# FFN weight preparation at start-up reworked: split transposes and copies, earlier low-part flag, first chunk's activations moved forward

A Trainium2 kernel in raw Bass, reviewed for correctness before it was run.

## The reference

~~~python
import numpy as np
import jax
import jax.numpy as jnp
def _softmax(x, axis=-1):
    return jax.nn.softmax(x, axis=axis)
def _gelu(x):
    return jax.nn.gelu(x, approximate=True)
def _silu(x):
    return jax.nn.silu(x)
def _sigmoid(x):
    return jax.nn.sigmoid(x)
def _layernorm(x, axis=-1, eps=1e-05):
    m = jnp.mean(x, axis=axis, keepdims=True)
    v = jnp.var(x, axis=axis, keepdims=True)
    return (x - m) / jnp.sqrt(v + eps)
def _scatter_add(tgt, idx, src, axis=0):
    return tgt.at[idx].add(src)
def _segment_sum(src, seg, n):
    return jax.ops.segment_sum(src, seg, n)
kernel_name = 'mk_macaron_d1_jaxref_r8_d968ab'
def setup_inputs(seed: int=0):
    np.random.seed(seed)
    _w = jnp.asarray
    def _L0_attn_setup():
        import jax, jax.numpy as jnp
        import numpy as np
        D_MODEL = 128
        N_HEADS = 4
        N_KV_HEADS = 2
        HEAD_DIM = D_MODEL // N_HEADS
        N_REP = N_HEADS // N_KV_HEADS
        EPS_RMS = 1e-06
        EPS_NORM = 1e-12
        def _rmsnorm(x, w):
            var = jnp.mean(jnp.square(x), axis=-1, keepdims=True)
            return x * jax.lax.rsqrt(var + EPS_RMS) * w
        def _l2norm(x):
            n = jnp.sqrt(jnp.sum(jnp.square(x), axis=-1, keepdims=True))
            return x / jnp.maximum(n, EPS_NORM)
        key = jax.random.key(seed)
        ks = jax.random.split(key, 8)
        B, L = (2, 512)
        s = 0.02
        return {'x': jax.random.normal(ks[0], (B, L, D_MODEL), dtype=jnp.float32), 'norm_w': jnp.ones((D_MODEL,), dtype=jnp.float32), 'Wq': jax.random.normal(ks[1], (D_MODEL, N_HEADS * HEAD_DIM), dtype=jnp.float32) * s, 'Wk': jax.random.normal(ks[2], (D_MODEL, N_KV_HEADS * HEAD_DIM), dtype=jnp.float32) * s, 'Wv': jax.random.normal(ks[3], (D_MODEL, N_KV_HEADS * HEAD_DIM), dtype=jnp.float32) * s, 'Wo': jax.random.normal(ks[4], (N_HEADS * HEAD_DIM, D_MODEL), dtype=jnp.float32) * s, 'gate': jnp.asarray(0.1, dtype=jnp.float32), 'log_temperature': jnp.asarray(np.log(10.0), dtype=jnp.float32)}
    _L0_attn_in = _L0_attn_setup()
    def _L0_ffn_setup():
        import jax, jax.numpy as jnp
        import numpy as np
        DIM = 128
        HIDDEN = 384
        SCALE = 1.0 / 127.0
        def _dequant(w_int, dtype):
            return w_int.astype(dtype) * jnp.asarray(SCALE, dtype)
        key = jax.random.key(seed)
        k_x, k_g, k_u, k_d = jax.random.split(key, 4)
        x = jax.random.normal(k_x, (4, 256, DIM), dtype=jnp.float32)
        w_gate = jax.random.randint(k_g, (HIDDEN, DIM), -127, 128, dtype=jnp.int32)
        w_up = jax.random.randint(k_u, (HIDDEN, DIM), -127, 128, dtype=jnp.int32)
        w_down = jax.random.randint(k_d, (DIM, HIDDEN), -127, 128, dtype=jnp.int32)
        return {'x': x, 'w_gate': w_gate, 'w_up': w_up, 'w_down': w_down}
    _L0_ffn_in = _L0_ffn_setup()
    _d = {'L0_attn_x': _L0_attn_in['x'], 'L0_attn_norm_w': _L0_attn_in['norm_w'], 'L0_attn_Wq': _L0_attn_in['Wq'], 'L0_attn_Wk': _L0_attn_in['Wk'], 'L0_attn_Wv': _L0_attn_in['Wv'], 'L0_attn_Wo': _L0_attn_in['Wo'], 'L0_attn_gate': _L0_attn_in['gate'], 'L0_attn_log_temperature': _L0_attn_in['log_temperature'], 'L0_ffn_w_gate': _L0_ffn_in['w_gate'], 'L0_ffn_w_up': _L0_ffn_in['w_up'], 'L0_ffn_w_down': _L0_ffn_in['w_down']}
    _x0 = _d['L0_attn_x']
    _d['L0_attn_x'] = jax.random.normal(jax.random.fold_in(jax.random.key(seed), 1), (8, 1024, 128), dtype=_x0.dtype)
    del _x0
    return _d
def reference(L0_attn_x, L0_attn_norm_w, L0_attn_Wq, L0_attn_Wk, L0_attn_Wv, L0_attn_Wo, L0_attn_gate, L0_attn_log_temperature, L0_ffn_w_gate, L0_ffn_w_up, L0_ffn_w_down):
    def _L0_attn_ref(x, norm_w, Wq, Wk, Wv, Wo, gate, log_temperature):
        import jax, jax.numpy as jnp
        import numpy as np
        D_MODEL = 128
        N_HEADS = 4
        N_KV_HEADS = 2
        HEAD_DIM = D_MODEL // N_HEADS
        N_REP = N_HEADS // N_KV_HEADS
        EPS_RMS = 1e-06
        EPS_NORM = 1e-12
        def _rmsnorm(x, w):
            var = jnp.mean(jnp.square(x), axis=-1, keepdims=True)
            return x * jax.lax.rsqrt(var + EPS_RMS) * w
        def _l2norm(x):
            n = jnp.sqrt(jnp.sum(jnp.square(x), axis=-1, keepdims=True))
            return x / jnp.maximum(n, EPS_NORM)
        B, L, D = x.shape
        h = _rmsnorm(x, norm_w)
        q = (h @ Wq).reshape(B, L, N_HEADS, HEAD_DIM).transpose(0, 2, 1, 3)
        k = (h @ Wk).reshape(B, L, N_KV_HEADS, HEAD_DIM).transpose(0, 2, 1, 3)
        v = (h @ Wv).reshape(B, L, N_KV_HEADS, HEAD_DIM).transpose(0, 2, 1, 3)
        if N_REP > 1:
            k = jnp.repeat(k, N_REP, axis=1)
            v = jnp.repeat(v, N_REP, axis=1)
        q = _l2norm(q)
        k = _l2norm(k)
        scale = jnp.exp(log_temperature)
        attn = jnp.einsum('bhqd,bhkd->bhqk', q, k) * scale
        causal = jnp.tril(jnp.ones((L, L), dtype=bool))
        attn = jnp.where(causal, attn, -jnp.inf)
        attn = jax.nn.softmax(attn, axis=-1)
        out = jnp.einsum('bhqk,bhkd->bhqd', attn, v).transpose(0, 2, 1, 3).reshape(B, L, D)
        out = out @ Wo
        return x + gate * out
    def _L0_ffn_ref(x, w_gate, w_up, w_down):
        import jax, jax.numpy as jnp
        import numpy as np
        DIM = 128
        HIDDEN = 384
        SCALE = 1.0 / 127.0
        def _dequant(w_int, dtype):
            return w_int.astype(dtype) * jnp.asarray(SCALE, dtype)
        wg = _dequant(w_gate, x.dtype)
        wu = _dequant(w_up, x.dtype)
        wd = _dequant(w_down, x.dtype)
        gate = jnp.einsum('bsd,hd->bsh', x, wg)
        up = jnp.einsum('bsd,hd->bsh', x, wu)
        h = jax.nn.silu(gate) * up
        return jnp.einsum('bsh,dh->bsd', h, wd)
    x = L0_attn_x
    x = x + 0.5 * _L0_ffn_ref(_layernorm(x, axis=-1), L0_ffn_w_gate, L0_ffn_w_up, L0_ffn_w_down)
    x = x + _L0_attn_ref(_layernorm(x, axis=-1), L0_attn_norm_w, L0_attn_Wq, L0_attn_Wk, L0_attn_Wv, L0_attn_Wo, L0_attn_gate, L0_attn_log_temperature)
    x = x + 0.5 * _L0_ffn_ref(_layernorm(x, axis=-1), L0_ffn_w_gate, L0_ffn_w_up, L0_ffn_w_down)
    return x
_drawn_inputs = setup_inputs
def setup_inputs(seed=0):
    import zlib
    import numpy as np
    out = dict(_drawn_inputs(seed))
    spreads = {'L0_attn_norm_w': (1.0, 0.6)}
    factors = {'L0_attn_Wq': 64.0, 'L0_attn_Wk': 64.0, 'L0_attn_Wv': 64.0, 'L0_attn_Wo': 64.0}
    for name, (base, spread) in spreads.items():
        noise = np.random.default_rng([zlib.crc32(name.encode()), seed]).standard_normal(out[name].shape)
        drawn = base * np.exp(spread * noise) if base else spread * noise
        out[name] = jnp.asarray(drawn.astype(out[name].dtype))
    for name, factor in factors.items():
        out[name] = (out[name] * factor).astype(out[name].dtype)
    return out
~~~

## The kernel before

This version passed the check below.

Parts that the change does not touch are left out, as marked.

~~~python
import concourse.bass as bass
from concourse import mybir
from contextlib import ExitStack
dt = mybir.dt
ALU = mybir.AluOpType
ACT = mybir.ActivationFunctionType
AXX = mybir.AxisListType.X
def macaron_kernel(nc, x, norm_w, wq, wk, wv, wo, gate, log_temp, w_gate, w_up, w_down, out):
    f32, f16, bf16, i32 = dt.float32, dt.float16, dt.bfloat16, dt.int32
    P = 128
    B, L, D = x.shape
    HID = w_gate.shape[0]
    NJ = HID // P
    DQ, DK = wq.shape[1], wk.shape[1]
    HD = 32
    NH, NKV = DQ // HD, DK // HD
    NQK = NH + NKV
    TPC = 4
    CH = TPC * P
    NT = B * L // P
    NC = NT // TPC
    TPB = L // P
    QCS = L // CH
    LN_EPS, RMS_EPS, L2_MIN = 1e-5, 1e-6, 1e-12
    QSCALE = 64.0
    HOT = 32.0
    MASKED = -3e38
# ... lines 28 to 30 left out
    with ctx:
        def sb(name, shape, d=f32):
            return ctx.enter_context(nc.sbuf_tensor(name, shape, d))
        def sem(name):
            return ctx.enter_context(nc.semaphore(name))
        X = sb("X", [P, NT, D])
        ident16 = sb("ident16", [P, P], f16)
        ident32 = sb("ident32", [P, P])
        causal = sb("causal", [P, P], bf16)
        ones32 = sb("ones32", [P, HD])
# ... lines 41 to 44 left out
        nhalf = sb("nhalf", [P, TPC])
        w_int = sb("w_int", [P, 3 * NJ, P], i32)
        w_flt = sb("w_flt", [P, 3 * NJ, P])
        w_nat = sb("w_nat", [P, 2, 3 * NJ, P], f16)
        WT = sb("WT", [P, 2, 3 * NJ, P], f16)
        qkvo = sb("qkvo", [P, DQ + 2 * DK + D])
        QKVO = sb("QKVO", [P, 2, DQ + 2 * DK + D], f16)
        NQKV = DQ + 2 * DK
        normw = sb("normw", [P, 1])
        colmax = sb("colmax", [P, 4])
        m4 = sb("m4", [4, 4])
        pw = sb("pw", [P, 4])
        ipw = sb("ipw", [P, 4])
        lomax = sb("lomax", [P, 1])
        lo1 = sb("lo1", [1, 1])
        loflag = sb("loflag", [1, 1], i32)
        hotflag = sb("hotflag", [1, 1], i32)
        k_silu = sb("k_silu", [P, 1])
        k_isilu = sb("k_isilu", [P, 1])
        k_ffn = sb("k_ffn", [P, 1])
        k_lim = sb("k_lim", [P, 1])
        k_exp = sb("k_exp", [P, 1])
        k_wo = sb("k_wo", [P, 1])
        gate_t = sb("gate_t", [P, 1])
        lt_t = sb("lt_t", [P, 1])
        bns = sb("bns", [P, TPC, 6])
        MV = [sb(f"MV{i}", [P, TPC, 2]) for i in range(2)]
        RS = [sb(f"RS{i}", [P, TPC]) for i in range(2)]
        NM = [sb(f"NM{i}", [P, TPC]) for i in range(2)]
        NB = [sb(f"NB{i}", [P, TPC]) for i in range(2)]
        XN = [sb(f"XN{i}", [P, TPC, P]) for i in range(2)]
        XT = [sb(f"XT{i}", [P, 2, CH], f16) for i in range(2)]
        NW = 1
        WD = sb("WD", [P, NW, P])
        SG = sb("SG", [P, NJ, CH])
        H = [sb(f"H{i}", [P, NJ, CH]) for i in range(2)]
        HH = [sb(f"HH{i}", [P, NJ - NW, CH], f16) for i in range(2)]
        HL = [sb(f"HL{i}", [P, NJ - NW, CH], f16) for i in range(2)]
        AMV = [sb(f"AMV{i}", [P, TPC, 2]) for i in range(2)]
        AN = [sb(f"AN{i}", [P, TPC, P]) for i in range(2)]
        AS = [sb(f"AS{i}", [P, 2, TPC, P], f16) for i in range(2)]
        AXT = [sb(f"AXT{i}", [P, 2, CH], f16) for i in range(2)]
        rv = [sb(f"rv{i}", [P, TPC]) for i in range(2)]
        RMS = [sb(f"RMS{i}", [P, TPC]) for i in range(2)]
        A1 = [sb(f"A1{i}", [P, TPC]) for i in range(2)]
        B1 = [sb(f"B1{i}", [P, TPC]) for i in range(2)]
        SQ = sb("SQ", [P, TPC, NQK * HD])
        SS2 = sb("SS", [P, 2, TPC, NQK])
        R2 = sb("R", [P, 2, TPC, NQK])
        RT = sb("RT", [P, 2, TPC, NQK])
        SS = [SS2[:, i, :, :] for i in range(2)]
        R = [R2[:, i, :, :] for i in range(2)]
        QN = [sb(f"QN{i}", [P, TPC, NQK, HD]) for i in range(2)]
        ST = [sb(f"ST{i}", [P, NQK, TPC, 4, HD], f16) for i in range(2)]
        QKT = [sb(f"QKT{i}", [P, QCS, NQK, CH], f16) for i in range(2)]
        V = [sb(f"V{i}", [P, TPB, NQKV]) for i in range(2)]
        PT = [sb(f"PT{i}", [P, NH, CH]) for i in range(2)]
        PVS = sb("PVS", [P, 2, CH])
        RD = sb("RD", [P, CH])
        MX = sb("MX", [P, 2, TPC, NH])
        MN = sb("MN", [P, TPC, NH])
        bridge = sb("bridge", [P, 1])
        ON = sb("ON", [P, CH])
        OH = sb("OH", [P, CH], f16)
        OL = sb("OL", [P, CH], f16)
        ps = ctx.enter_context(nc.psum_tensor("ps", [P, 8, CH], f32))
        bank = [ps[:, 2 * i:2 * i + 2, :] for i in range(4)]
        G, U = ps[:, 0:NJ, :], ps[:, NJ:2 * NJ, :]
        XP = bank[3][:, 0, :]
        DN = bank[3][:, 1, :].rearrange("p (t d) -> p t d", t=TPC)
        SCORES = bank[0:2]
        PVD = bank[2][:, :, :]
        MB = [bank[3][:, i, :] for i in range(2)]
        w_bank = [bank[2][:, 0, :], bank[2][:, 1, :], bank[0][:, 1, :]]
        s_xin = [sem(f"s_xin{i}") for i in range(2)]
        (s_w, s_wo_in, s_one, s_wready, s_wprep, s_wt, s_wpe, s_kact, s_const) = [sem("s_" + n) for n in (
            "w", "wo_in", "one", "wready", "wprep", "wt", "wpe", "kact", "const")]
        (s_stat, s_rstd, s_xn, s_xp, s_xh, s_xl, s_gate, s_up, s_silu, s_h, s_hh, s_hl, s_dn,
         s_res, s_out, s_wd) = [sem("s_" + n) for n in (
            "stat", "rstd", "xn", "xp", "xh", "xl", "gate", "up", "silu", "h", "hh", "hl", "dn",
            "res", "out", "wd")]
        (a_stat, a_rstd, a_coef, a_xn, a_y, a_xh, a_xl, a_sq, a_ss, a_inv, a_qn, a_hi, a_h2, a_lo, a_full,
         a_free, a_cp, a_s, a_exp, a_pv, a_pvc, a_rd, a_on, a_oh, a_ol, a_mx, a_last) = [sem("a_" + n) for n in (
            "stat", "rstd", "coef", "xn", "y", "xh", "xl", "sq", "ss", "inv", "qn", "hi", "h2", "lo",
            "full", "free", "cp", "s", "exp", "pv", "pvc", "rd", "on", "oh", "ol", "mx", "last")]
        d_x, d_t, d_u = [[sem(f"{n}{i}") for i in range(2)] for n in ("d_x", "d_t", "d_u")]
        block = ctx.enter_context(nc.Block())
        def drive(eng, step, n, head, tail):
            for i in range(head):
                step(i, i)
            with eng.Fori(0, (n - head - tail) // 2) as it:
                for u in range(2):
                    step(head + u, it * 2 + (head + u))
            for i in range(n - tail, n):
                step(i, i)
        def pipeline(eng, ops, early=(), after={}):
            lo, hi = min(o for o, _ in ops), max(o for o, _ in ops)
            first = 2 - lo
            first += (NC - hi - first) % 2
            def step(k, c):
                for off, op in ops:
                    if 0 <= k + off < NC and (op, k + off) not in early:
                        op(k + off, c + off)
            for i in range(-hi, first):
                step(i, i)
            with eng.Fori(0, (NC - hi - first) // 2) as it:
                for u in range(2):
                    step(first + u, it * 2 + (first + u))
            for i in range(NC - hi, NC - lo):
                step(i, i)
                if i in after:
                    after[i]()
        def tiles(c):
            return X[:, bass.ds(c * TPC, TPC), :] if not isinstance(c, int) else \
                X[:, c * TPC:(c + 1) * TPC, :]
        def tile(c, t):
            if isinstance(c, int):
                return X[:, c * TPC + t, :]
            return X[:, bass.ds(c * TPC + t, 1), :].rearrange("p t d -> p (t d)")
        def o_norm(e, m, first=False):
            e.wait_ge(a_pvc, 2 * m + 2)
# ... lines 166 to 170 left out
        def o_hi(e, m):
            e.wait_ge(a_on, m + 1)
            e.activation(OH[:, :], ON[:, :], ACT.Copy).then_inc(a_oh, 1)
        def o_lo(e, m):
            e.wait_ge(a_oh, m + 1)
            e.tensor_tensor(OL[:, :], ON[:, :], OH[:, :], ALU.subtract).then_inc(a_ol, 1)
        def ffn_dve(e, ph, when=None, after={}):
            def stats(k, c):
# ... lines 179 to 191 left out
            def aggregate(k, c):
                for t in range(TPC):
                    i = e.bn_aggr(MV[k % 2][:, t, :], bns[:, t, :])
                i.then_inc(s_stat, 1)
            def x_lo(k, c):
                e.wait_ge(s_xh, c + NC * ph + 1)
                e.tensor_tensor(XT[k % 2][:, 1, :], XP, XT[k % 2][:, 0, :], ALU.subtract)\
                    .then_inc(s_xl, 1)
            def hidden(k, c):
# ... lines 201 to 207 left out
            def residual(k, c):
                e.wait_ge(s_dn, c + NC * ph + 1)
                e.scalar_tensor_tensor(tiles(c), DN, k_ffn[:, 0:1], tiles(c),
                                       ALU.mult, ALU.add).then_inc(s_res, 1)
            def last_o_norm(k, c):
                if ph and k == 0:
                    o_norm(e, 2 * B - 1)
            def last_wo_out(k, c):
                if ph and k == 0:
                    e.wait_ge(a_last, 1)
                    e.scalar_tensor_tensor(tiles(2 * B - 1), DN, k_wo[:, 0:1], tiles(2 * B - 1),
                                           ALU.mult, ALU.add).then_inc(a_last, 1)
            stages = (stats, sums_there, aggregate)
            early = [[(op, 0) for op in stages], [(op, 1) for op in stages]]
            if ph:
                early = [[(op, c) for c in range(4) for op in stages], [(x_lo, 0)]]
            if when is not None:
                for op, c in early[when]:
                    op(c, c)
                return
            early = sum(early, [])
            pipeline(e, [(0, hidden), (2, x_lo), (1, last_o_norm), (5, stats), (5, sums_there),
                         (0, last_wo_out), (-1, residual), (5, aggregate)],
                     early, after)
        def ffn_pool(e, ph, when=None, after={}):
            def rstd(k, c):
# ... lines 234 to 247 left out
            def h_lo(k, c):
                e.wait_ge(s_hh, c + NC * ph + 1)
                e.tensor_tensor(HL[k % 2][:, :, :], H[k % 2][:, NW:, :], HH[k % 2][:, :, :],
                                ALU.subtract).then_inc(s_hl, 1)
            early = [[(rstd, 0), (rstd, 1)]]
            if ph:
                early += [[(rstd, 2), (rstd, 3)]]
            if when is not None:
                for op, c in early[when]:
                    op(c, c)
                return
            pipeline(e, [(4, rstd), (0, h_lo)], sum(early, []), after)
        def ffn_act(e, ph, when=None, after={}):
            def normalise(k, c):
                g = c + NC * ph
                e.wait_ge(s_rstd, 4 * g + 4)
# ... lines 264 to 268 left out
                i.then_inc(s_xn, 1)
            def x_hi(k, c):
                g = c + NC * ph
                e.wait_ge(s_xp, g + 1)
                if k >= 2 or ph:
                    e.wait_ge(s_up, g - 1)
                e.activation(XT[k % 2][:, 0, :], XP, ACT.Copy).then_inc(s_xh, 1)
            def silu(k, c):
                g = c + NC * ph
                e.wait_ge(s_gate, g + 1)
                if k >= 1 or ph:
                    e.wait_ge(s_h, g)
                e.activation(SG[:, :, :], G, ACT.Silu, scale=k_silu[:, 0:1]).then_inc(s_silu, 1)
            def h_hi(k, c):
                e.wait_ge(s_h, c + NC * ph + 1)
                e.activation(HH[k % 2][:, :, :], H[k % 2][:, NW:, :], ACT.Copy).then_inc(s_hh, 1)
            def last_o_hi(k, c):
                if ph and k == 0:
                    o_hi(e, 2 * B - 1)
            early = [(normalise, 0)]
            if ph:
                early += [(normalise, 1), (x_hi, 0), (normalise, 2)]
            if when is not None:
                op, c = early[when]
                op(c, c)
                return
            pipeline(e, [(0, silu), (2, x_hi), (0, last_o_hi), (3, normalise), (0, h_hi)],
                     early, after)
        def ffn_pe(e, ph, low, when=None):
            def x_t(k, c):
                g = c + NC * ph
# ... lines 300 to 302 left out
                for t in range(TPC):
                    i = e.transpose(XP[:, t * P:(t + 1) * P], XN[k % 2][:, t, :], ident32[:, :])
                i.then_inc(s_xp, 1)
            def products(k, w, out):
                passes = [(0, 0), (0, 1)] + [(1, 0)] * low
                for j in range(NJ):
                    for a, (wp, xp) in enumerate(passes):
                        i = e.matmul(out[:, j, :], WT[:, wp, w * NJ + j, :], XT[k % 2][:, xp, :],
                                     start=a == 0, stop=a == len(passes) - 1)
                return i
            def gate_(k, c):
                g = c + NC * ph
                e.wait_ge(s_xl, g + 1)
                if k >= 1 or ph:
                    e.wait_ge(s_silu, g)
                if ph and k == 0:
                    e.wait_ge(a_exp, 2 * NG * B)
                products(k, 0, G).then_inc(s_gate, 1)
            def up(k, c):
                g = c + NC * ph
                if k >= 1 or ph:
                    e.wait_ge(s_h, g)
                if ph and k == 0:
                    e.wait_ge(a_pvc, 4 * B)
                products(k, 1, U).then_inc(s_up, 1)
            def down(k, c):
                g = c + NC * ph
                e.wait_ge(s_hl, g + 1)
                if k >= 1 or ph:
                    e.wait_ge(s_res, g)
                if ph == 0 and k == 0:
                    e.wait_ge(s_wd, 1)
                if ph and k == 0:
                    e.wait_ge(a_last, 2)
                passes = [(hp, wp, j) for hp, wp in [(0, 0), (1, 0)] + [(0, 1)] * low
                          for j in range(NW, NJ)]
                for a, (hp, wp, j) in enumerate(passes):
                    for t in range(TPC):
                        e.matmul(DN[:, t, :],
                                 (HH, HL)[hp][k % 2][:, j - NW, t * P:(t + 1) * P],
                                 WT[:, wp, 2 * NJ + j, :], start=a == 0 and t == 0,
                                 stop=False, skip_group_check=True)
                for j in range(NW):
                    for t in range(TPC):
                        i = e.matmul(DN[:, t, :], H[k % 2][:, j, t * P:(t + 1) * P], WD[:, j, :],
                                     start=False, stop=j == NW - 1, skip_group_check=True)
                i.then_inc(s_dn, 1)
            def last_wo(k, c):
                if ph and k == 0:
                    e.wait_ge(a_ol, 2 * B)
                    project(e, DN.rearrange("p t d -> p (t d)")).then_inc(a_last, 1)
            early = [(x_t, 0)]
            if ph:
                early += [(x_t, 1)]
            if when is not None:
                op, c = early[when]
                op(c, c)
                return
            pipeline(e, [(1, gate_), (-1, down), (1, up), (0, last_wo), (3, x_t)], early)
        def project(e, dst):
            for t in range(TPC):
                for a, (o_, wp) in enumerate([(OH, 0), (OL, 0), (OH, 1)]):
                    i_ = e.matmul(dst[:, t * P:(t + 1) * P], o_[:, t * P:(t + 1) * P],
                                  QKVO[:, wp, NQKV:], start=a == 0, stop=a == 2)
            return i_
        groups = [(qc, i) for qc in range(QCS) for i in range(TPC * (qc + 1))]
        NG = len(groups)
        G0 = TPC
        USES = {0: [("qkv", 0, 0), ("qkv", 0, 1)], 1: [("qkv", 1, 0), ("qkv", 1, 1)],
                3: [("wo", 1)], 8: [("rows", 0)], 10: [("wo", 0)], 11: [("rows", 1)]}
        MOVED = {0: [], 1: [], 3: USES[0], 4: USES[1]}
        FIRST = [("qkv", h, c) for h in range(2) for c in range(2)] + [("rows", 0)]
        LATE = [("rows", 1)]
        def row_uses(half):
            return [("m", half, h, t, kb) for h in range(NH) for t in range(TPC)
                    for kb in range(half + 1)]
        def bank_uses(shift):
            def planned(us):
                return [v for u in us
                        for v in ([u] if u[0] != "rows" else row_uses(u[1]) if shift else [])]
            def uses_in(k, g):
                us = MOVED.get(g, USES.get(g, [])) if k == 0 else USES.get(g, [])
                return planned([u for u in us if not (u[0] != "wo" and k == B - 1)
                                and not (u == ("wo", 1) and k == 0)])
            seq = [(None, u) for u in planned(FIRST) + planned(LATE)] + \
                  [(k, u) for k in range(B) for g in range(NG) for u in uses_in(k, g)]
            reads = {a_cp: 0, a_free: 0}
            USE = {}
# ... lines 391 to 395 left out
            PER = {a_cp: sum(u[0] == "qkv" for u in in_batch),
# ... lines 397 to 403 left out
            def await_read(e, k, b, u):
                n, s, v = USE[k, u]
                e.wait_ge(s, at_batch(s, k, b, v))
            return uses_in, await_full, await_read, seq, USE
        def width(g):
            qc, i = groups[g]
            return CH - max(0, i - TPC * qc) * P
        def att_pe(e, shift):
            uses_in, _, await_read, seq, USE = bank_uses(shift)
            def scores(k, b, g, hp):
                qc, i = groups[g]
                n = width(g)
                G = b * NG + g
# ... lines 417 to 430 left out
            def weigh(k, b, g):
                qc, i = groups[g]
                n = width(g)
                G = b * NG + g
# ... lines 435 to 513 left out
        def att_act(e, shift, first=None):
            _, await_full, await_read, _, _ = bank_uses(shift)
            def exps(k, b, g):
                n = width(g)
                G = b * NG + g
                for hp in range(2):
# ... lines 520 to 522 left out
                    e.activation(PT[g % 2][:, 2 * hp:2 * hp + 2, 0:n], SCORES[hp][:, :, 0:n], ACT.Exp,
                                 scale=k_exp[:, 0:1]).then_inc(a_exp, 1)
            def x_hi(m, half):
                e.wait_ge(a_xn, m + 1)
                if m is not half:
                    e.wait_ge(d_x[half], (m - half) * 8)
                e.activation(AS[half][:, 0, :, :], AN[half][:, :, :], ACT.Copy).then_inc(a_xh, 1)
            def qkv_out(kk, m, k, b, half):
                for c in range(2):
                    src = await_full(e, k, b, ("qkv", half, c))
                    t0 = half * TPC + 2 * c
                    e.activation(V[kk % 2][:, t0:t0 + 2, :], src.rearrange("p (t n) -> p t n", t=2),
                                 ACT.Copy).then_inc(a_cp, 1)
                await_read(e, k, b, ("qkv", half, 1))
                t0 = half * TPC
# ... lines 538 to 541 left out
            def stack_hi(m, half):
# ... lines 543 to 545 left out
                e.activation(ST[half][:, :, :, 0, :].rearrange("p h t d -> p t h d"),
                             QN[half][:, :, :, :], ACT.Copy).then_inc(a_hi, 1)
            def pv_out(m, G, first=False):
                e.wait_ge(a_pv, G)
                if not first:
                    e.wait_ge(a_on, m)
                for i in range(2):
                    e.activation(PVS[:, i, :], PVD[:, i, :], ACT.Copy).then_inc(a_pvc, 1)
            if first is not None:
                x_hi(first[1], first[1])
# ... lines 556 to 561 left out
            HEAD = {5: 0, 6: 1, 7: 2, 9: 3}
# ... lines 563 to 592 left out
        def att_pool(e, first=None):
            def rstds(m, half):
# ... lines 595 to 606 left out
                e.tensor_tensor(B1[half][:, :], rv[half][:, :], AMV[half][:, :, 0], ALU.mult).then_inc(a_coef, 1)
            def x_lo(m, half):
                e.wait_ge(a_xh, m + 1)
                e.tensor_tensor(AS[half][:, 1, :, :], AN[half][:, :, :], AS[half][:, 0, :, :],
                                ALU.subtract).then_inc(a_xl, 1)
            def stack_lo(m, half):
                e.wait_ge(a_hi, m + 1)
# ... lines 614 to 616 left out
                e.tensor_tensor(ST[half][:, NH:NQK, :, 1, :], qn[:, NH:NQK, :, :],
                                ST[half][:, NH:NQK, :, 0, :], ALU.subtract).then_inc(a_lo, 1)
            if first is not None:
                {"rstds": rstds, "x_lo": x_lo}[first[0]](first[1], first[1])
# ... lines 621 to 649 left out
        def att_dve(e, shift, first=None):
            _, await_full, await_read, _, _ = bank_uses(shift)
            def stats(m, c, half):
# ... lines 653 to 663 left out
                i.then_inc(a_stat, 1)
            def normalise(m, c, half):
                e.wait_ge(a_rstd, m + 1)
                if not (isinstance(m, int) and m < 2):
# ... lines 668 to 679 left out
            def sums(m, half):
                e.wait_ge(a_sq, m + 1)
                e.tensor_reduce(SS[half][:, :, :], SQ[:, :, :].rearrange("p t (h d) -> p t h d", d=HD),
                                AXX, ALU.add).then_inc(a_ss, 1)
                e.wait_ge(a_ss, 2 * m + 1)
                e.tensor_scalar(SS[half][:, :, :], SS[half][:, :, :], 1.0 / (QSCALE * QSCALE), k_lim[:, 0:1],
                                ALU.mult, ALU.max).then_inc(a_ss, 1)
            def norms(b):
                n = 10 * b
# ... lines 689 to 717 left out
            def rows(m, k, b, half):
                if not shift:
                    return
                for _, h, t, kb in [u[1:] for u in row_uses(half)]:
                    src = await_full(e, k, b, ("m", half, h, t, kb))
                    e.tensor_reduce(MX[:, kb, t, h:h + 1], src[:, 0:CH if kb < half else (t + 1) * P],
                                    AXX, ALU.max).then_inc(a_free, 1)
                await_read(e, k, b, ("m", half, NH - 1, TPC - 1, half))
                e.tensor_tensor(MN[:, :, :], MX[:, 0, :, :], MX[:, half, :, :], ALU.max)\
# ... lines 727 to 733 left out
            def wo_out(k, b, u, c):
                src = await_full(e, k, b, u).rearrange("p (t d) -> p t d", t=TPC)
                e.scalar_tensor_tensor(tiles(c), src, k_wo[:, 0:1], tiles(c), ALU.mult, ALU.add)\
                    .then_inc(a_free, 1)
# ... lines 738 to 803 left out
        def turn(e, shift):
# ... lines 805 to 811 left out
            def stack(m, heads, done):
                e.dma_start(QKT[m // QCS % 2][:, m % 2, 0:heads, :].rearrange("p h (t n) -> p (h t) n", n=P),
                            ST[m % 2][:, 0:heads, :, :, :].rearrange("p h t s d -> p (h t) (s d)"),
                            transpose=True).then_inc(done, 16)
            def qk(m):
                e.wait_ge(a_lo, m + 1)
# ... lines 818 to 834 left out
        def _(e):
            e.dma_start(X[:, 0:TPC, :], xt[:, 0:TPC, :]).then_inc(s_xin[0], 16)
            e.dma_start(w_int[:, 0:NJ, :], w_gate.rearrange("(j p) d -> p j d", p=P)).then_inc(s_w, 16)
            e.dma_start(w_int[:, NJ:2 * NJ, :], w_up.rearrange("(j p) d -> p j d", p=P))\
                .then_inc(s_w, 16)
            e.dma_start(w_int[:, 2 * NJ:3 * NJ, :], w_down.rearrange("d (j p) -> d j p", p=P))\
                .then_inc(s_w, 16)
            e.dma_start(X[:, TPC:2 * TPC, :], xt[:, TPC:2 * TPC, :]).then_inc(s_xin[1], 16)
            for c in range(2, NC):
                e.wait_ge(s_xin[c % 2], (c // 2) * 16)
                e.dma_start(X[:, c * TPC:(c + 1) * TPC, :], xt[:, c * TPC:(c + 1) * TPC, :])\
                    .then_inc(s_xin[c % 2], 16)
            e.wait_ge(s_wready, 2)
            by_heat(e, turn)
            for c in range(NC):
# ... lines 850 to 854 left out
        def _(e):
            e.memset(ident16[:, :], 0.0)
            e.memset(ident32[:, :], 0.0)
            e.memset(causal[:, :], 0.0)
            e.memset(ones32[:, :], 1.0)
# ... lines 860 to 866 left out
            e.wait_ge(s_const, 1)
            e.memset(ST[0][:, NH:NQK, :, 3, 0:2], 1.0)
            e.memset(ST[1][:, NH:NQK, :, 3, 0:2], 1.0)
            for m in (ident16, ident32):
                e.affine_select(out=m[:, :], in_=m[:, :], compare_op=ALU.not_equal, fill=1.0, base=0,
                                pattern=[[-1, P]], channel_multiplier=1)
            e.affine_select(out=causal[:, :], in_=causal[:, :], compare_op=ALU.is_ge, fill=MASKED,
                            base=0, pattern=[[1, P]], channel_multiplier=-1).then_inc(s_const, 1)
            ffn_pool(e, 0, 0)
            e.wait_ge(s_wt, 3)
            e.tensor_tensor(WD[:, :, :], WT[:, 0, 2 * NJ:2 * NJ + NW, :], WT[:, 1, 2 * NJ:2 * NJ + NW, :],
                            ALU.add).then_inc(s_wd, 1)
            ffn_pool(e, 0, None, {NC - 3: lambda: att_pool(e, ("rstds", 0)),
                               NC - 2: lambda: att_pool(e, ("rstds", 1)),
                               NC - 1: lambda: [att_pool(e, ("x_lo", h)) for h in range(2)]})
            att_pool(e)
            ffn_pool(e, 1)
        @block.scalar
        def _(e):
            e.dma_start(qkvo[:, 0:DQ], wq).then_inc(s_wo_in, 16)
            e.dma_start(qkvo[:, DQ:DQ + DK], wk).then_inc(s_wo_in, 16)
            e.dma_start(qkvo[:, DQ + DK:NQKV], wv).then_inc(s_wo_in, 16)
            e.dma_start(qkvo[:, NQKV:], wo).then_inc(s_wo_in, 16)
            e.dma_start(normw[:, :], norm_w.rearrange("(p a) -> p a", a=1)).then_inc(s_wo_in, 16)
            e.dma_start(gate_t[:, :], bass.AP(gate.tensor, 0, on_all)).then_inc(s_wo_in, 16)
            e.dma_start(lt_t[:, :], bass.AP(log_temp.tensor, 0, on_all)).then_inc(s_wo_in, 16)
            e.wait_ge(s_wo_in, 7 * 16)
            e.activation(k_exp[:, :], lt_t[:, :], ACT.Exp).then_inc(s_kact, 1)
            ffn_act(e, 0, 0)
            w16 = WT[:, :, :, :].rearrange("p s j n -> p (s j) n")
            for r in range(3):
                e.wait_ge(s_wpe, 3 + r)
                lo, hi = 8 * r, min(8 * r + 8, 6 * NJ)
                src = w_bank[r].bitcast(f16).rearrange("p (j n) -> p j n", n=P)
                e.activation(w16[:, lo:hi, :], src[:, 0:hi - lo, :], ACT.Copy).then_inc(s_wt, 1)
            e.wait_ge(s_wready, 1)
            ffn_act(e, 0, None, {NC - 1: lambda: [att_act(e, False, ("x_hi", h)) for h in range(2)]})
            e.wait_ge(s_wready, 2)
            by_heat(e, att_act)
            ffn_act(e, 1)
        @block.vector
        def _(e):
            n = [0]
            def link(i):
                n[0] += 1
                i.then_inc(s_one, 1)
                e.wait_ge(s_one, n[0])
            ffn_dve(e, 0, 0)
            e.wait_ge(s_w, 3 * 16)
            link(e.tensor_copy(w_flt[:, :, :], w_int[:, :, :]))
            e.tensor_reduce(colmax[:, 0:1], w_flt[:, 0:2 * NJ, :].rearrange("p a b -> p (a b)"), AXX,
                            ALU.max, apply_absolute_value=True)
            e.tensor_reduce(colmax[:, 1:2], w_flt[:, 2 * NJ:, :].rearrange("p a b -> p (a b)"), AXX,
                            ALU.max, apply_absolute_value=True)
            e.wait_ge(s_wo_in, 7 * 16)
            link(e.tensor_scalar(qkvo[:, 0:NQKV], qkvo[:, 0:NQKV], normw[:, 0:1], None, ALU.mult))
            e.tensor_reduce(colmax[:, 2:3], qkvo[:, 0:NQKV], AXX, ALU.max, apply_absolute_value=True)
            e.tensor_reduce(colmax[:, 3:4], qkvo[:, NQKV:], AXX, ALU.max, apply_absolute_value=True)\
                .then_inc(s_wprep, 1)
            e.wait_ge(s_wpe, 1)
            link(e.tensor_reduce(m4[:, 0:1], bank[0][0:4, 0, 0:P], AXX, ALU.max))
            link(e.tensor_scalar(m4[:, 1:2], m4[:, 0:1], 1e-30, None, ALU.max))
            link(e.tensor_scalar(m4[:, 2:3].bitcast(i32), m4[:, 1:2].bitcast(i32), 0x7f800000, None,
                                 ALU.bitwise_and))
            e.tensor_scalar(m4[:, 3:4], m4[:, 2:3], 2.0, None, ALU.mult).then_inc(s_wprep, 1)
            ffn_dve(e, 0, 1)
            e.wait_ge(s_wpe, 2)
            link(e.tensor_copy(pw[:, :], bank[1][:, 0, 0:4]))
            link(e.tensor_scalar(ipw[:, :].bitcast(i32), pw[:, :].bitcast(i32), -1.0,
                                 float(0x7f000000), ALU.mult, ALU.add))
            link(e.tensor_scalar(w_flt[:, 0:2 * NJ, :], w_flt[:, 0:2 * NJ, :], ipw[:, 0:1], None,
                                 ALU.mult))
            link(e.tensor_scalar(w_flt[:, 2 * NJ:, :], w_flt[:, 2 * NJ:, :], ipw[:, 1:2], None,
                                 ALU.mult))
            link(e.tensor_copy(w_nat[:, 0, :, :], w_flt[:, :, :]))
            e.tensor_tensor(w_nat[:, 1, :, :], w_flt[:, :, :], w_nat[:, 0, :, :], ALU.subtract)\
                .then_inc(s_wprep, 1)
            e.wait_ge(s_wprep, 3)
            e.tensor_reduce(lomax[:, :], w_nat[:, 1, :, :].rearrange("p a b -> p (a b)"), AXX,
                            ALU.max, apply_absolute_value=True).then_inc(s_wprep, 1)
            link(e.tensor_scalar(k_silu[:, :], pw[:, 0:1], 1.0 / 127.0, None, ALU.mult))
            link(e.reciprocal(k_isilu[:, :], k_silu[:, :]))
            link(e.tensor_scalar(k_ffn[:, :], k_silu[:, :], k_silu[:, 0:1], 0.5 / 127.0, ALU.mult,
                                 ALU.mult))
            link(e.tensor_scalar(k_ffn[:, :], k_ffn[:, :], pw[:, 1:2], None, ALU.mult))
            e.wait_ge(s_wpe, 6)
            link(e.tensor_reduce(lo1[:, :], bank[1][0:1, 1, 0:P], AXX, ALU.max))
            e.tensor_scalar(loflag[:, :], lo1[:, :], 0.0, None, ALU.is_gt).then_inc(s_wready, 1)
            def attention_weights():
                link(e.tensor_scalar(qkvo[:, 0:NQKV], qkvo[:, 0:NQKV], ipw[:, 2:3], None, ALU.mult))
                link(e.tensor_scalar(qkvo[:, NQKV:], qkvo[:, NQKV:], ipw[:, 3:4], None, ALU.mult))
                link(e.tensor_copy(QKVO[:, 0, :], qkvo[:, :]))
                link(e.tensor_tensor(QKVO[:, 1, :], qkvo[:, :], QKVO[:, 0, :], ALU.subtract))
                link(e.tensor_scalar(k_lim[:, :], ipw[:, 2:3], ipw[:, 2:3], None, ALU.mult))
                link(e.tensor_scalar(k_lim[:, :], k_lim[:, :], (L2_MIN / QSCALE) ** 2, 1e-37, ALU.mult,
                                     ALU.max))
                link(e.tensor_scalar(k_wo[:, :], gate_t[:, :], pw[:, 2:3], pw[:, 3:4], ALU.mult, ALU.mult))
                e.wait_ge(s_kact, 1)
                link(e.tensor_scalar(hotflag[:, :], k_exp[0:1, 0:1], HOT, None, ALU.is_gt))
                e.tensor_scalar(k_exp[:, :], k_exp[:, :], 1.0 / (QSCALE * QSCALE), None, ALU.mult)\
                    .then_inc(s_wready, 1)
            def first_rows(stage):
                for half in range(2):
                    att_dve(e, False, (stage, half))
            ffn_dve(e, 0, None, {NC - 4: lambda: first_rows("stats"),
                              NC - 1: lambda: (first_rows("normalise"), attention_weights()),
                              NC: lambda: first_rows("add_norm")})
            by_heat(e, att_dve)
            ffn_dve(e, 1)
        @block.tensor
        def _(e):
            e.wait_ge(s_const, 2)
            e.wait_ge(s_wprep, 1)
            e.matmul(bank[0][0:4, 0, 0:P], colmax[:, :], ident32[:, :], is_transpose=True,
                     start=True, stop=True).then_inc(s_wpe, 1)
            e.wait_ge(s_wprep, 2)
            e.matmul(bank[1][:, 0, 0:4], m4[:, 3:4].to_broadcast([4, P]), ident32[0:4, 0:4],
                     start=True, stop=True).then_inc(s_wpe, 1)
            e.wait_ge(s_wprep, 3)
            blocks = [(s, j) for s in range(2) for j in range(3 * NJ)]
            for r in range(3):
                dst = w_bank[r].bitcast(f16)
                for a, (s, j) in enumerate(blocks[8 * r:8 * r + 8]):
                    i = e.transpose(dst[:, a * P:(a + 1) * P], w_nat[:, s, j, :], ident16[:, :])
                i.then_inc(s_wpe, 1)
            e.wait_ge(s_wprep, 4)
            e.matmul(bank[1][0:1, 1, 0:P], lomax[:, :], ident32[:, :], is_transpose=True,
                     start=True, stop=True).then_inc(s_wpe, 1)
            ffn_pe(e, 0, 0, 0)
            e.wait_ge(s_wt, 3)
            e.wait_ge(s_wready, 1)
            low = e.value_load(loflag[0:1, 0:1], min_val=0, max_val=1)
            def ffn(ph):
                with e.If(low > 0):
                    ffn_pe(e, ph, 1)
                with e.Else():
                    ffn_pe(e, ph, 0)
            ffn(0)
            e.wait_ge(s_res, NC)
            e.wait_ge(s_wready, 2)
            by_heat(e, att_pe)
            ffn(1)
_INS = ["L0_attn_x", "L0_attn_norm_w", "L0_attn_Wq", "L0_attn_Wk", "L0_attn_Wv", "L0_attn_Wo",
        "L0_attn_gate", "L0_attn_log_temperature", "L0_ffn_w_gate", "L0_ffn_w_up", "L0_ffn_w_down"]
def kernel(**inputs):
# ... lines 1012 to 1016 left out
    for name in _INS:
# ... lines 1018 to 1021 left out
        args.append(nc.dram_tensor(f"in_{name}", a.shape, mybir.dt.from_np(a.dtype),
                                   kind="ExternalInput").ap())
    shape = arrays["in_L0_attn_x"].shape
    args.append(nc.dram_tensor("result", shape, mybir.dt.float32, kind="ExternalOutput").ap())
    macaron_kernel(nc, *args)
    r = _run(nc, [arrays], core_ids=[0])
    return r.results[0]["result"]
~~~

## The change

The change shortens the start-up before the first FFN. The flag for a low weight half now comes straight from the largest absolute integer weight (above 2048), so the tensor engine can choose its branch before the split weights exist. The high weight parts are transposed and copied out first by the scalar engine, while the vector engine builds the low parts and copies those out itself. The first chunk's transpose and its high/low split also move ahead of the weight transposes and copies on their engines, and the consumers get narrower waits on the weight parts.

~~~diff
--- before.py
+++ after.py
@@ -50,14 +50,14 @@
         qkvo = sb("qkvo", [P, DQ + 2 * DK + D])
         QKVO = sb("QKVO", [P, 2, DQ + 2 * DK + D], f16)
         NQKV = DQ + 2 * DK
         normw = sb("normw", [P, 1])
-        colmax = sb("colmax", [P, 4])
+        colmax = sb("colmax", [P, 5])
         m4 = sb("m4", [4, 4])
         pw = sb("pw", [P, 4])
         ipw = sb("ipw", [P, 4])
-        lomax = sb("lomax", [P, 1])
         lo1 = sb("lo1", [1, 1])
+        warm = sb("warm", [P, 1])
         loflag = sb("loflag", [1, 1], i32)
         hotflag = sb("hotflag", [1, 1], i32)
         k_silu = sb("k_silu", [P, 1])
         k_isilu = sb("k_isilu", [P, 1])
@@ -114,10 +114,12 @@
         DN = bank[3][:, 1, :].rearrange("p (t d) -> p t d", t=TPC)
         SCORES = bank[0:2]
         PVD = bank[2][:, :, :]
         MB = [bank[3][:, i, :] for i in range(2)]
-        w_bank = [bank[2][:, 0, :], bank[2][:, 1, :], bank[0][:, 1, :]]
+        w_bank = [bank[2][:, 0, :], bank[2][:, 1, :], bank[3][:, 1, :], bank[1][:, 1, :]]
+        w_parts = [(0, 2 * NJ), (2 * NJ, 3 * NJ), (3 * NJ, 3 * NJ + 8), (3 * NJ + 8, 6 * NJ)]
         s_xin = [sem(f"s_xin{i}") for i in range(2)]
+        s_low, s_wtl = sem("s_low"), sem("s_wtl")
         (s_w, s_wo_in, s_one, s_wready, s_wprep, s_wt, s_wpe, s_kact, s_const) = [sem("s_" + n) for n in (
             "w", "wo_in", "one", "wready", "wprep", "wt", "wpe", "kact", "const")]
         (s_stat, s_rstd, s_xn, s_xp, s_xh, s_xl, s_gate, s_up, s_silu, s_h, s_hh, s_hl, s_dn,
          s_res, s_out, s_wd) = [sem("s_" + n) for n in (
@@ -127,8 +129,12 @@
          a_free, a_cp, a_s, a_exp, a_pv, a_pvc, a_rd, a_on, a_oh, a_ol, a_mx, a_last) = [sem("a_" + n) for n in (
             "stat", "rstd", "coef", "xn", "y", "xh", "xl", "sq", "ss", "inv", "qn", "hi", "h2", "lo",
             "full", "free", "cp", "s", "exp", "pv", "pvc", "rd", "on", "oh", "ol", "mx", "last")]
         d_x, d_t, d_u = [[sem(f"{n}{i}") for i in range(2)] for n in ("d_x", "d_t", "d_u")]
+        w16 = WT[:, :, :, :].rearrange("p s j n -> p (s j) n")
+        def w_part(r):
+            lo, hi = w_parts[r]
+            return w_bank[r].bitcast(f16).rearrange("p (j n) -> p j n", n=P)[:, 0:hi - lo, :]
         block = ctx.enter_context(nc.Block())
         def drive(eng, step, n, head, tail):
             for i in range(head):
                 step(i, i)
@@ -217,9 +223,9 @@
                     e.wait_ge(a_last, 1)
                     e.scalar_tensor_tensor(tiles(2 * B - 1), DN, k_wo[:, 0:1], tiles(2 * B - 1),
                                            ALU.mult, ALU.add).then_inc(a_last, 1)
             stages = (stats, sums_there, aggregate)
-            early = [[(op, 0) for op in stages], [(op, 1) for op in stages]]
+            early = [[(op, 0) for op in stages], [(op, 1) for op in stages], [(x_lo, 0)]]
             if ph:
                 early = [[(op, c) for c in range(4) for op in stages], [(x_lo, 0)]]
             if when is not None:
                 for op, c in early[when]:
@@ -284,11 +290,11 @@
                 e.activation(HH[k % 2][:, :, :], H[k % 2][:, NW:, :], ACT.Copy).then_inc(s_hh, 1)
             def last_o_hi(k, c):
                 if ph and k == 0:
                     o_hi(e, 2 * B - 1)
-            early = [(normalise, 0)]
+            early = [(normalise, 0), (x_hi, 0)]
             if ph:
-                early += [(normalise, 1), (x_hi, 0), (normalise, 2)]
+                early = [(normalise, 0), (normalise, 1), (x_hi, 0), (normalise, 2)]
             if when is not None:
                 op, c = early[when]
                 op(c, c)
                 return
@@ -314,8 +320,12 @@
                 g = c + NC * ph
                 e.wait_ge(s_xl, g + 1)
                 if k >= 1 or ph:
                     e.wait_ge(s_silu, g)
+                if ph == 0 and k == 0:
+                    e.wait_ge(s_wt, 1)
+                    if low:
+                        e.wait_ge(s_wtl, 2)
                 if ph and k == 0:
                     e.wait_ge(a_exp, 2 * NG * B)
                 products(k, 0, G).then_inc(s_gate, 1)
             def up(k, c):
@@ -330,8 +340,9 @@
                 e.wait_ge(s_hl, g + 1)
                 if k >= 1 or ph:
                     e.wait_ge(s_res, g)
                 if ph == 0 and k == 0:
+                    e.wait_ge(s_wt, 2)
                     e.wait_ge(s_wd, 1)
                 if ph and k == 0:
                     e.wait_ge(a_last, 2)
                 passes = [(hp, wp, j) for hp, wp in [(0, 0), (1, 0)] + [(0, 1)] * low
@@ -872,9 +883,10 @@
                                 pattern=[[-1, P]], channel_multiplier=1)
             e.affine_select(out=causal[:, :], in_=causal[:, :], compare_op=ALU.is_ge, fill=MASKED,
                             base=0, pattern=[[1, P]], channel_multiplier=-1).then_inc(s_const, 1)
             ffn_pool(e, 0, 0)
-            e.wait_ge(s_wt, 3)
+            e.wait_ge(s_wt, 2)
+            e.wait_ge(s_wtl, 2)
             e.tensor_tensor(WD[:, :, :], WT[:, 0, 2 * NJ:2 * NJ + NW, :], WT[:, 1, 2 * NJ:2 * NJ + NW, :],
                             ALU.add).then_inc(s_wd, 1)
             ffn_pool(e, 0, None, {NC - 3: lambda: att_pool(e, ("rstds", 0)),
                                NC - 2: lambda: att_pool(e, ("rstds", 1)),
@@ -892,14 +904,14 @@
             e.dma_start(lt_t[:, :], bass.AP(log_temp.tensor, 0, on_all)).then_inc(s_wo_in, 16)
             e.wait_ge(s_wo_in, 7 * 16)
             e.activation(k_exp[:, :], lt_t[:, :], ACT.Exp).then_inc(s_kact, 1)
             ffn_act(e, 0, 0)
-            w16 = WT[:, :, :, :].rearrange("p s j n -> p (s j) n")
-            for r in range(3):
+            e.activation(warm[:, :], lt_t[:, :], ACT.Silu)
+            ffn_act(e, 0, 1)
+            for r in range(2):
                 e.wait_ge(s_wpe, 3 + r)
-                lo, hi = 8 * r, min(8 * r + 8, 6 * NJ)
-                src = w_bank[r].bitcast(f16).rearrange("p (j n) -> p j n", n=P)
-                e.activation(w16[:, lo:hi, :], src[:, 0:hi - lo, :], ACT.Copy).then_inc(s_wt, 1)
+                lo, hi = w_parts[r]
+                e.activation(w16[:, lo:hi, :], w_part(r), ACT.Copy).then_inc(s_wt, 1)
             e.wait_ge(s_wready, 1)
             ffn_act(e, 0, None, {NC - 1: lambda: [att_act(e, False, ("x_hi", h)) for h in range(2)]})
             e.wait_ge(s_wready, 2)
             by_heat(e, att_act)
@@ -919,8 +931,9 @@
             e.tensor_reduce(colmax[:, 1:2], w_flt[:, 2 * NJ:, :].rearrange("p a b -> p (a b)"), AXX,
                             ALU.max, apply_absolute_value=True)
             e.wait_ge(s_wo_in, 7 * 16)
             link(e.tensor_scalar(qkvo[:, 0:NQKV], qkvo[:, 0:NQKV], normw[:, 0:1], None, ALU.mult))
+            e.tensor_tensor(colmax[:, 4:5], colmax[:, 0:1], colmax[:, 1:2], ALU.max)
             e.tensor_reduce(colmax[:, 2:3], qkvo[:, 0:NQKV], AXX, ALU.max, apply_absolute_value=True)
             e.tensor_reduce(colmax[:, 3:4], qkvo[:, NQKV:], AXX, ALU.max, apply_absolute_value=True)\
                 .then_inc(s_wprep, 1)
             e.wait_ge(s_wpe, 1)
@@ -928,31 +941,35 @@
             link(e.tensor_scalar(m4[:, 1:2], m4[:, 0:1], 1e-30, None, ALU.max))
             link(e.tensor_scalar(m4[:, 2:3].bitcast(i32), m4[:, 1:2].bitcast(i32), 0x7f800000, None,
                                  ALU.bitwise_and))
             e.tensor_scalar(m4[:, 3:4], m4[:, 2:3], 2.0, None, ALU.mult).then_inc(s_wprep, 1)
+            link(e.tensor_reduce(lo1[:, :], bank[0][0:1, 1, 0:P], AXX, ALU.max))
+            e.tensor_scalar(loflag[:, :], lo1[:, :], 2048.0, None, ALU.is_gt).then_inc(s_low, 1)
             ffn_dve(e, 0, 1)
             e.wait_ge(s_wpe, 2)
             link(e.tensor_copy(pw[:, :], bank[1][:, 0, 0:4]))
             link(e.tensor_scalar(ipw[:, :].bitcast(i32), pw[:, :].bitcast(i32), -1.0,
                                  float(0x7f000000), ALU.mult, ALU.add))
-            link(e.tensor_scalar(w_flt[:, 0:2 * NJ, :], w_flt[:, 0:2 * NJ, :], ipw[:, 0:1], None,
-                                 ALU.mult))
-            link(e.tensor_scalar(w_flt[:, 2 * NJ:, :], w_flt[:, 2 * NJ:, :], ipw[:, 1:2], None,
-                                 ALU.mult))
-            link(e.tensor_copy(w_nat[:, 0, :, :], w_flt[:, :, :]))
-            e.tensor_tensor(w_nat[:, 1, :, :], w_flt[:, :, :], w_nat[:, 0, :, :], ALU.subtract)\
-                .then_inc(s_wprep, 1)
+            cuts = [(0, 2 * NJ), (2 * NJ, 3 * NJ)]
+            for c, (lo, hi) in enumerate(cuts):
+                i = e.tensor_scalar(w_nat[:, 0, lo:hi, :], w_flt[:, lo:hi, :], ipw[:, c:c + 1], None, ALU.mult)
+            i.then_inc(s_wprep, 1)
+            ffn_dve(e, 0, 2)
             e.wait_ge(s_wprep, 3)
-            e.tensor_reduce(lomax[:, :], w_nat[:, 1, :, :].rearrange("p a b -> p (a b)"), AXX,
-                            ALU.max, apply_absolute_value=True).then_inc(s_wprep, 1)
+            for c, (lo, hi) in enumerate(cuts):
+                i = e.scalar_tensor_tensor(w_nat[:, 1, lo:hi, :], w_flt[:, lo:hi, :], ipw[:, c:c + 1],
+                                           w_nat[:, 0, lo:hi, :], ALU.mult, ALU.subtract)
+            i.then_inc(s_wprep, 1)
             link(e.tensor_scalar(k_silu[:, :], pw[:, 0:1], 1.0 / 127.0, None, ALU.mult))
             link(e.reciprocal(k_isilu[:, :], k_silu[:, :]))
             link(e.tensor_scalar(k_ffn[:, :], k_silu[:, :], k_silu[:, 0:1], 0.5 / 127.0, ALU.mult,
                                  ALU.mult))
-            link(e.tensor_scalar(k_ffn[:, :], k_ffn[:, :], pw[:, 1:2], None, ALU.mult))
-            e.wait_ge(s_wpe, 6)
-            link(e.tensor_reduce(lo1[:, :], bank[1][0:1, 1, 0:P], AXX, ALU.max))
-            e.tensor_scalar(loflag[:, :], lo1[:, :], 0.0, None, ALU.is_gt).then_inc(s_wready, 1)
+            e.tensor_scalar(k_ffn[:, :], k_ffn[:, :], pw[:, 1:2], None, ALU.mult).then_inc(s_wready, 1)
+            for r in range(2, 4):
+                e.wait_ge(s_wpe, 3 + r)
+                lo, hi = w_parts[r]
+                e.tensor_copy(w16[:, lo:hi, :], w_part(r)).then_inc(s_wtl, 1)
+            e.wait_ge(s_wready, 1)
             def attention_weights():
                 link(e.tensor_scalar(qkvo[:, 0:NQKV], qkvo[:, 0:NQKV], ipw[:, 2:3], None, ALU.mult))
                 link(e.tensor_scalar(qkvo[:, NQKV:], qkvo[:, NQKV:], ipw[:, 3:4], None, ALU.mult))
                 link(e.tensor_copy(QKVO[:, 0, :], qkvo[:, :]))
@@ -976,27 +993,26 @@
         @block.tensor
         def _(e):
             e.wait_ge(s_const, 2)
             e.wait_ge(s_wprep, 1)
-            e.matmul(bank[0][0:4, 0, 0:P], colmax[:, :], ident32[:, :], is_transpose=True,
+            e.matmul(bank[0][0:4, 0, 0:P], colmax[:, 0:4], ident32[:, :], is_transpose=True,
+                     start=True, stop=True)
+            e.matmul(bank[0][0:1, 1, 0:P], colmax[:, 4:5], ident32[:, :], is_transpose=True,
                      start=True, stop=True).then_inc(s_wpe, 1)
             e.wait_ge(s_wprep, 2)
             e.matmul(bank[1][:, 0, 0:4], m4[:, 3:4].to_broadcast([4, P]), ident32[0:4, 0:4],
                      start=True, stop=True).then_inc(s_wpe, 1)
-            e.wait_ge(s_wprep, 3)
+            ffn_pe(e, 0, 0, 0)
+            e.wait_ge(s_low, 1)
+            low = e.value_load(loflag[0:1, 0:1], min_val=0, max_val=1)
             blocks = [(s, j) for s in range(2) for j in range(3 * NJ)]
-            for r in range(3):
+            for r in range(4):
+                if r in (0, 2):
+                    e.wait_ge(s_wprep, 3 + r // 2)
                 dst = w_bank[r].bitcast(f16)
-                for a, (s, j) in enumerate(blocks[8 * r:8 * r + 8]):
+                for a, (s, j) in enumerate(blocks[slice(*w_parts[r])]):
                     i = e.transpose(dst[:, a * P:(a + 1) * P], w_nat[:, s, j, :], ident16[:, :])
                 i.then_inc(s_wpe, 1)
-            e.wait_ge(s_wprep, 4)
-            e.matmul(bank[1][0:1, 1, 0:P], lomax[:, :], ident32[:, :], is_transpose=True,
-                     start=True, stop=True).then_inc(s_wpe, 1)
-            ffn_pe(e, 0, 0, 0)
-            e.wait_ge(s_wt, 3)
-            e.wait_ge(s_wready, 1)
-            low = e.value_load(loflag[0:1, 0:1], min_val=0, max_val=1)
             def ffn(ph):
                 with e.If(low > 0):
                     ffn_pe(e, ph, 1)
                 with e.Else():
~~~

## The check

The check is the build for the chip, then a run in the instruction-level simulator with its race detector on. The run must end, and the outputs must be finite and agree with the reference within bounds. The ways it can end:

A. it passes
B. a data race: two accesses to the same memory (SBUF, PSUM or DRAM) that nothing orders, a PSUM bank conflict among them
C. a semaphore race: a wait that different increments can meet, or an increment or clear that is not ordered with a wait and can change what the wait sees
D. deadlock or hang: instructions wait on each other for ever, whether the build finds the cycle, the simulator stops, or the run times out
E. NaN or inf turns up in an output or on the way
F. wrong values: finite, but they differ from the reference by more than the check allows
G. a read of memory that was never written or still holds another tile's data, or an access out of bounds
H. the build refuses the kernel: no space, an operand or instruction that the hardware rules do not allow, or a check of the builder such as low-precision accumulation
I. the chip stops the program with an error

## The review, before the run

Sizes: NC = 16 and NJ = 3, so there are 18 weight blocks. `w_parts` is (0,6), (6,9), (9,17), (17,18), and eight f16 blocks fill exactly one 2 KiB bank. `w_bank` is PSUM banks 4, 5, 7 and 3. `G` is banks 0-2, `U` is 3-5, `XP` is 6 and `DN` is 7. The old blanket waits on the tensor engine (`s_wt` 3, `s_wready` 1) are gone, so every staging bank needs its own ordering against its first FFN write.

**Banks 0, 1, 2 (before `gate_(0)`).**
- Bank 0 is read by the vector engine before `s_wprep` 2.
- Bank 1 is read for `lo1` before `s_low` 1.
- Bank 2 is read into `pw` before `s_wprep` 3.
- The tensor engine waits on all three. Safe.

**Bank 4 (part 0).** ACT's copy raises `s_wt` to 1, and `gate_(0)` waits for that before `up(0)`. Safe.

**Bank 5 (part 1).** `up(0)` has no `s_wt` 2 wait. However, `x_t(1)` precedes it on the tensor engine and needs ACT's `normalise(1)`, which ACT issues after both of its copies. This is ordered indirectly (the wait in `x_t` is in elided lines).

**Bank 7 (part 2).** `down(0)` waits for `s_wd` 1. Pool raises it after `e.wait_ge(s_wtl, 2)`. Safe.

**Bank 3 (part 3).** The tensor engine transposes block 17 here and raises `s_wpe` to 6. The vector engine then reads it with `e.tensor_copy(w16[:, lo:hi, :], w_part(r)).then_inc(s_wtl, 1)`, raising `s_wtl` to 2. Bank 3 is also `U[:, 0, :]`, the first target of `products(k, 1, U)` in `up(0)`.

The only `s_wtl` wait on the tensor engine sits under `if low:` in `gate_`. Drawn weights are at most 127, so 127 > 2048 is false, `low` is 0 and the `Else` branch runs without it.

The other waits the tensor engine meets before `up(0)`:
- `x_t(1)` needs `normalise(1)`. That needs `s_wready` 1, raised on `k_ffn` before the two vector copies, and `rstd(1)`, which Pool runs early.
- `x_t(1)` and `gate_(0)` need `s_xl` 1. That `x_lo(0)` is now the early stage `ffn_dve(e, 0, 2)`, also before the copies.
- `gate_(0)` needs `s_wt` 1, which comes from ACT.
- `up(0)` itself waits only `if k >= 1 or ph` or `if ph and k == 0`, so it waits for nothing.

The first waits that would cover the copy are those of `x_t(2)`, one of them on `s_xl` 2, and they come after `up(0)`. The read of bank 3 and the matmul write over it are therefore unordered. In likely timing the short copy ends first, since normalise, four transposes and six 512-column matmuls intervene. That is not an ordering. The Trainium skill's PSUM page also says an overlap of two engines on one bank and quadrant raises a collision error.

**Semaphore counts.** `s_wprep` goes 1 (`colmax`), 2 (`m4`), 3 (high part), 4 (low part), matching the waits. `s_wpe` goes 1, 2, then 3 to 6. `s_wt` ends at 2, `s_wtl` at 2 and `s_low` at 1. `s_wready` 1 precedes ACT's `silu`, and the vector engine waits for it before `residual` reads `k_ffn`. Each increment has one source engine.

**Deadlock.** `x_t(0)` needs only `normalise(0)`; `x_hi(0)` follows `s_xp` 1; `x_lo(0)` follows `s_xh` 1. The vector engine reaches `s_wprep` 2, `s_low` and `s_wprep` 3 without needing later tensor work. There is no cycle.

**Same-engine reads.** `colmax[:, 4:5]` is computed after a linked instruction, so columns 0 and 1 are complete. The low part waits for `s_wprep` 3. `WD` waits for both copy semaphores.

**Numerics.** Integers up to 2048 times a power of two are exact in f16, so the threshold is sound. `scalar_tensor_tensor` recomputes the scaled weight and subtracts the high part, as before. `warm` is written and never read. `lt_t` is loaded before the warm-up.

**Shapes.** `colmax[:, 0:4]` and `[:, 4:5]` give 4 and 1 output rows. The bitcasts and block slices fit.

Least trusted: `up(0)` writing bank 3 with `low` = 0.

Chances: A 14%, B 78%, C 2%, D 2%, E 0.5%, F 1%, G 1%, H 1%, I 0.5%.

Forecast: B

## The result

The version failed with a data race.

~~~text
PsumBankConflict: PSUM bank conflict (core 0): PE WRITE(ps) and the earlier DVE READ(ps) both use PSUM bank 3, partitions 0-31, and nothing orders them: the earlier instruction is DVE instruction #42 and engine PE is only synchronized with DVE instructions through #40. Two engines may not access one 2048-byte PSUM bank within the same 32-partition quadrant at the same time, reads included and whether or not their bytes overlap (here partitions 0-127 on DVE and 0-127 on PE): the bank is one single-ported RAM per partition and the hardware does not arbitrate. On trn2 the NEFF runs to completion and NRT reports TRAINIUM_NC_ERROR_TYPE_PSUM_COLLISION (NRT_EXEC_COMPLETED_WITH_ERR, code 1004), a colliding read can return corrupted data and a colliding Activation or DVE write is mostly dropped; measured for every pairing of a PE write, an Activation read or write and a DVE read or write in one block, clean across quadrants and across banks. Order the two with a semaphore wait, or put them on different banks. (neuron-cc's scheduler fences such pairs, in a pass concourse does not run; Tile serializes the accesses to each PSUM bank.)
Prior Instruction I-3213 : DVE TensorCopy wait:S[s_wpe]>=6 out=[dt.float16@WT_set+2176:[[2304, 128], [1, 128]]] in=[dt.float16@ps_set+3072:[[8192, 128], [1, 128]]]  update:S[s_wtl]++1
Current Instruction I-7156 :  PE Matmult out=[dt.float32@ps_set+1536:[[4096, 128], [1, 512]]] in=[dt.float16@XT0_set:[[1024, 128], [1, 512]], dt.float16@WT_set+384:[[2304, 128], [1, 128]]] start_tensor_calc=True stop_tensor_calc=False tile_size=(128, 128) tile_position=(0, 0) 
~~~

## The repair

A later version passed the same check. Against the failing version:

~~~diff
--- before.py
+++ after.py
@@ -326,18 +326,21 @@
                     if low:
                         e.wait_ge(s_wtl, 2)
                 if ph and k == 0:
                     e.wait_ge(a_exp, 2 * NG * B)
                 products(k, 0, G).then_inc(s_gate, 1)
             def up(k, c):
                 g = c + NC * ph
                 if k >= 1 or ph:
                     e.wait_ge(s_h, g)
+                if ph == 0 and k == 0:
+                    e.wait_ge(s_wt, 2)
+                    e.wait_ge(s_wtl, 2)
                 if ph and k == 0:
                     e.wait_ge(a_pvc, 4 * B)
                 products(k, 1, U).then_inc(s_up, 1)
             def down(k, c):
                 g = c + NC * ph
                 e.wait_ge(s_hl, g + 1)
                 if k >= 1 or ph:
                     e.wait_ge(s_res, g)
                 if ph == 0 and k == 0:
~~~

## Why

**The fault.** The change gives the fourth group of weight transposes a staging bank that the first FFN chunk soon overwrites. The last entry of `w_bank` is `bank[1][:, 1, :]`, which is PSUM bank 3. With NJ = 3, `U` is `ps[:, NJ:2 * NJ, :]`, banks 3 to 5, so `U[:, 0, :]` is the same bank.

The vector engine empties that bank with `e.tensor_copy(w16[:, lo:hi, :], w_part(r)).then_inc(s_wtl, 1)` at r = 3, for block 17 alone. The tool's operands match. The read starts at f16 element 3072 and the write at f32 element 1536, and both are byte 6144, the start of bank 3. The copy's output is `WT_set+2176`, and 2176 = 17 × 128. The matmul's weights are at `WT_set+384`, and 384 = 3 × 128, which is the first product of `up`.

**What was dropped.** Before the change the tensor engine waited for `s_wt` 3 and `s_wready` 1 ahead of the whole FFN except the first chunk's transposes, which write bank 6 and no staging bank, so no FFN write could meet a weight copy. The change removes both waits and spreads narrower ones over the consumers. `gate_` takes `s_wtl` 2 only under `if low:`, and `down` is covered through `s_wd`. `up` gets nothing: at k = 0 and ph = 0 none of its conditional waits applies.

The drawn weights have magnitude at most 127, so `2048.0, None, ALU.is_gt` yields 0 and the `Else` branch runs without the `s_wtl` wait.

**Order on the tensor engine.** The offsets in `pipeline` give `x_t(1)` first, then `gate_(0)`, `up(0)` and `x_t(2)`. By `up(0)` the tensor engine has followed ACT's normalise of chunk 1. ACT issues that after `e.wait_ge(s_wready, 1)`, which the last `k_ffn` instruction raises.

The two copies come straight after `k_ffn` in the vector engine's stream. This agrees with the message: if waits are not numbered, #40 is the `k_ffn` instruction, #41 the copy for r = 2, and #42 the copy for r = 3. The known order stops two instructions short of the read.

**The repair.** In `up`, under `if ph == 0 and k == 0:`, it adds `e.wait_ge(s_wt, 2)` and `e.wait_ge(s_wtl, 2)`. The second line removes the reported fault. The count reaches 2 only when the r = 3 copy has completed, and the wait stands before the first write of `U` whatever the value of `low`. It is a true ordering, so it cures the race. It adds no cycle: the copies wait for `s_wpe` 5 and 6, which the tensor engine raises before `up`, and the vector engine's waits ahead of them need nothing later from the tensor engine.

`e.wait_ge(s_wt, 2)` concerns bank 5, which holds part 1 and is also `U[:, 2, :]`. The message does not mention that bank. ACT copies both of its parts before the `s_wready` wait, so the chain that brings the tensor engine to #40 already passes those copies. That line therefore seems to state an order the code already had. No run with only the `s_wtl` line is shown.

**Not settled.** The run stopped at the first matmul of `up`, so the failing version itself shows nothing about later accesses. The waits inside `x_t` are in lines left out, so the chain through it is inferred from the code around it and the #40 in the message. The branch with `low` = 1 was not run with these inputs.

## On a chip

Yes, if the copy and the matmul overlap in time: the tool message and the Trainium skill's PSUM page both say that two engines on one bank and quadrant raise a collision error (status 1004) and that a colliding read can return wrong data. Block 17 is a low half of the down weights that the `low` = 0 products never use, so by the code the misread itself would not reach the result there. How often the two would overlap is not shown.

## The review in hindsight

The forecast was right, and for the reported pair: `up(0)` writing bank 3 against the vector engine's copy of part 3. The deciding step was to map each entry of `w_bank` onto `G`, `U`, `XP` and `DN`, then ask for each bank which wait precedes its first FFN write. It worked out from the drawn weights that `low` is 0, so the one `s_wtl` wait in `gate_` is not executed. It then checked each remaining wait and found that none of them needs the copies; the tool's "only synchronized with DVE instructions through #40" agrees.

One small looseness: it states that `x_t(2)` waits "on `s_xl` 2" as a fact, although the waits in `x_t` are left out. Nothing depended on it, because `x_t(2)` comes after `up(0)` in the step order.

## What to carry to other kernels

When one broad wait is split into narrower ones, list every PSUM bank it protected and find, for each, the new wait between its last reader and its next writer. The write that reuses a staging bank has to be ordered after the bank's last read, by its own wait or through a chain of waits; a wait placed for the users of the copied data need not do this. Check waits placed under a branch separately for each value of the condition: here the tensor engine's own `s_wtl` wait existed only where `low` was set, while the bank was reused either way.
